# A change to a kernel

A Trainium2 kernel in Tile for eight cores. Each change is traced through the code before it is run; then its result is given, and at the end why.

## The inputs

From the reference program:

~~~python
kernel_name = 'mk_metaformer_d1_conv_nchw256_r4_0c400a'
_drawn_inputs = setup_float32
def setup_float32(seed: int=0):
    np.random.seed(seed)
    _w = jnp.asarray
    def _rec_inputs():
        import jax
        import jax.numpy as jnp
        _gk = jax.random.key(0)
        x = -0.0003957 + 1 * jax.random.normal(jax.random.fold_in(_gk, 1), (16, 64, 56, 56), jnp.float32)
        return x
    x = _rec_inputs()
    def _L0_conv_setup():
        import jax, jax.numpy as jnp
        import numpy as np
        B, C, H, W = (16, 64, 56, 56)
        K = 7
        G = 16
        RR = 4
        CR = C // RR
        EPS = 1e-05
        key = jax.random.key(0)
        ks = jax.random.split(key, 7)
        s1 = 1.0 / np.sqrt(C)
        s2 = 1.0 / np.sqrt(CR)
        return {'x': jax.random.normal(ks[0], (B, C, H, W), jnp.float32), 'w1': jax.random.uniform(ks[1], (CR, C), jnp.float32, -s1, s1), 'b1': jax.random.uniform(ks[2], (CR,), jnp.float32, -s1, s1), 'gamma': jnp.ones((CR,), jnp.float32), 'beta': jnp.zeros((CR,), jnp.float32), 'w2': jax.random.uniform(ks[3], (K * K * G, CR), jnp.float32, -s2, s2), 'b2': jax.random.uniform(ks[4], (K * K * G,), jnp.float32, -s2, s2)}
    _L0_conv_all = _L0_conv_setup()
    _L0_conv_in = {k: v for k, v in _L0_conv_all.items() if k in ('w1', 'b1', 'gamma', 'beta', 'w2', 'b2')}
    del _L0_conv_all
    def _L0_ffn_setup():
        import jax, jax.numpy as jnp
        import numpy as np
        TOP_K = 2
        key = jax.random.key(0)
        ks = jax.random.split(key, 4)
        B, L, D, H, E = (8, 1024, 64, 256, 8)
        s = 0.02
        return {'x': jax.random.normal(ks[0], (B, L, D), jnp.float32), 'Wg': jax.random.normal(ks[1], (D, E), jnp.float32) * s, 'bg': jnp.zeros((E,), jnp.float32), 'W1': jax.random.normal(ks[2], (E, D, H), jnp.float32) * s, 'b1': jnp.zeros((E, H), jnp.float32), 'W2': jax.random.normal(ks[3], (E, H, D), jnp.float32) * s, 'b2': jnp.zeros((E, D), jnp.float32)}
    _L0_ffn_all = _L0_ffn_setup()
    _L0_ffn_in = {k: v for k, v in _L0_ffn_all.items() if k in ('Wg', 'bg', 'W1', 'b1', 'W2', 'b2')}
    del _L0_ffn_all
    return {'x': x, 'L0_conv_w1': _L0_conv_in['w1'], 'L0_conv_b1': _L0_conv_in['b1'], 'L0_conv_gamma': _L0_conv_in['gamma'], 'L0_conv_beta': _L0_conv_in['beta'], 'L0_conv_w2': _L0_conv_in['w2'], 'L0_conv_b2': _L0_conv_in['b2'], 'L0_ffn_Wg': _L0_ffn_in['Wg'], 'L0_ffn_bg': _L0_ffn_in['bg'], 'L0_ffn_W1': _L0_ffn_in['W1'], 'L0_ffn_b1': _L0_ffn_in['b1'], 'L0_ffn_W2': _L0_ffn_in['W2'], 'L0_ffn_b2': _L0_ffn_in['b2']}
def setup_float32(seed=0):
    import zlib
    import numpy as np
    out = dict(_drawn_inputs(seed))
    spreads = {'L0_conv_gamma': (1.0, 0.2),
     'L0_conv_beta': (0.0, 0.1),
     'L0_ffn_bg': (0.0, 0.496),
     'L0_ffn_b1': (0.0, 0.8),
     'L0_ffn_b2': (0.0, 0.368)}
    factors = {'L0_conv_b1': 8.0, 'L0_ffn_Wg': 2.804, 'L0_ffn_W1': 8.0, 'L0_ffn_W2': 7.475}
    for name, (base, spread) in spreads.items():
        noise = np.random.default_rng([zlib.crc32(name.encode()), seed]).standard_normal(out[name].shape)
        drawn = base * np.exp(spread * noise) if base else spread * noise
        out[name] = jnp.asarray(drawn.astype(out[name].dtype))
    for name, factor in factors.items():
        out[name] = (out[name] * factor).astype(out[name].dtype)
    return out
def setup_inputs():
    return {k: jnp.asarray(v).astype(jnp.bfloat16) for k, v in setup_float32(0).items()}
~~~

## The kernel

This version passes the check below.

~~~python
import numpy as np
import concourse.bass as bass
import concourse.tile as tile
from concourse import mybir
BF = mybir.dt.bfloat16
F32 = mybir.dt.float32
HF = mybir.dt.float16
ACT = mybir.ActivationFunctionType
ALU = mybir.AluOpType
AX = mybir.AxisListType
H = W = 56
PX = H * W
NB = 7
TS = 448
STEPS = (4, 8, 8, 8, 8, 8, 8, 4)
NS = len(STEPS)
H0 = [sum(STEPS[:s]) for s in range(NS)]
KK = 17
M7 = 7 * KK
WP = 62
ROW = WP * 128
def input_shard_spec():
    return {"x": (("core_a", "core_b", "hbm"), None, None, None)}
def _consts():
    c = np.zeros((128, 128 + 128 + 64 + 7 + 7 * 91 + M7), np.float32)
    o = 0
    blk = np.eye(64) - 1.0 / 64
    c[0:64, 0:64] = blk
    c[64:128, 64:128] = blk
    o = 128
    c[:, o : o + 128] = np.eye(128)
    o = 256
    c[0:64, o : o + 64] = np.eye(64)
    c[64:128, o : o + 64] = np.eye(64)
    o = 320
    for w in range(7):
        c[w * KK : (w + 1) * KK, o + w] = 1.0
    o = 327
    for w in range(7):
        for i in range(7):
            for j in range(7):
                c[i * 7 + j, o + w * 91 + i * 13 + w + j] = 1.0
    o = 327 + 637
    for w in range(7):
        for k in range(KK):
            c[k, o + w * KK + k] = 1.0
    sel = np.zeros((128, M7), np.float32)
    for w in range(7):
        for v in range(7):
            for k in range(KK):
                sel[w * KK + k, v * KK + k] = 1.0 / 56.0
    return c.astype(np.float16), sel
def kernel(tc: tile.TileContext, ins: dict, outs: list) -> None:
    nc = tc.nc
    x = ins["x"]
    out = outs[0]
    groups = [list(range(8))]
    cnp, selnp = _consts()
    cdram = nc.inline_tensor(cnp, name="k_consts")
    sdram = nc.inline_tensor(selnp, name="k_sel")
    zdram = nc.inline_tensor(np.zeros(8192, np.float16), name="k_zero")
    with (
        tc.tile_pool(name="const", bufs=1) as cp,
        tc.tile_pool(name="big", bufs=1) as bp,
        tc.tile_pool(name="work", bufs=2) as wp,
        tc.tile_pool(name="psum", bufs=1, space=bass.MemoryType.PSUM) as pp,
        tc.tile_pool(name="dram", bufs=1, space=bass.MemoryType.DRAM) as dp,
    ):
        with tc.manual_schedule(engines={mybir.EngineType.PE, mybir.EngineType.Activation, mybir.EngineType.DVE, mybir.EngineType.Pool, mybir.EngineType.SP}):
            V, S, G, P = nc.vector, nc.scalar, nc.gpsimd, nc.tensor
            x_sb = bp.tile([128, PX], BF, name="x_sb")
            xf = x[:, :, :, :].rearrange("i c h w -> (i c) (h w)")
            cst = cp.tile([128, cnp.shape[1]], HF, name="cst")
            S.dma_start(out=cst[:], in_=cdram[:, :])
            for q in range(4):
                n = PX // 4
                nc.sync.dma_start(out=x_sb[:, q * n : (q + 1) * n], in_=xf[:, q * n : (q + 1) * n])
            eps_ln = cp.tile([128, 1], F32, name="eps_ln")
            V.memset(eps_ln[:], 1e-6)
            eps_bn = cp.tile([128, 1], F32, name="eps_bn")
            V.memset(eps_bn[:], 1e-5)
            warm = cp.tile([128, 1], F32, name="warm")
            S.activation(warm[:], eps_bn[:], ACT.Sqrt)
            zt = cp.tile([128, 384], HF, name="zt")
            V.memset(zt[:], 0.0)
            s_w2 = cp.tile([49, 16, KK], BF, name="s_w2")
            S.dma_start(out=s_w2[:, :, 0:16], in_=ins["L0_conv_w2"][:, :].rearrange("(t g) k -> t g k", g=16))
            S.dma_start(out=s_w2[:, :, 16:17], in_=ins["L0_conv_b2"][:].rearrange("(t g k) -> t g k", g=16, k=1))
            sel_f = cp.tile([128, M7], F32, name="sel_f")
            S.dma_start(out=sel_f[:], in_=sdram[:, :])
            cen = cst[:, 0:128]
            idn = cst[:, 128:256]
            ii = cst[:, 256:320]
            sel7 = cst[:, 320:327]
            w1p = cp.tile([128, 7, M7], BF, name="w1p")
            V.memset(w1p[:], 0.0)
            gb = cp.tile([KK, 2], BF, name="gb")
            V.memset(gb[:, 0:1], 0.0)
            V.memset(gb[:, 1:2], 1.0)
            st = cp.tile([128, 2], F32, name="st")
            V.memset(st[:], 0.0)
            tnt = [cp.tile([128, 4, 2, 64], HF, name=f"tnt{v}") for v in range(2)]
            for v in range(2):
                V.memset(tnt[v][:, :, :, 63:64], 1.0)
            imt = [bp.tile([128, 8 * 8 * 128], HF, name=f"im{v}") for v in range(2)]
            for v in range(2):
                z = zdram[0:1]
                S.dma_start(out=imt[v][91:128, :], in_=bass.AP(z.tensor, z.offset, [[0, 37], [1, 8192]]))
            img_t = dp.tile([WP, WP, 128], HF, name="img_t")
            for a in (0, 59):
                G.dma_start(
                    out=img_t[a : a + 3, :, :].rearrange("w h c -> (w h c)").rearrange("(p f) -> p f", p=128),
                    in_=zt[:, 0:186],
                )
                G.dma_start(out=img_t[3:59, a : a + 3, :].rearrange("w h c -> w (h c)"), in_=zt[0:56, :])
            w1t = cp.tile([128, 16], BF, name="w1t")
            for i in range(2):
                G.dma_start(out=w1t[64 * i : 64 * i + 64, :], in_=ins["L0_conv_w1"][:, :].rearrange("k c -> c k"))
            G.dma_start(out=gb[0:16, 0:1], in_=ins["L0_conv_gamma"][:].rearrange("(k o) -> k o", o=1))
            G.dma_start(out=gb[0:16, 1:2], in_=ins["L0_conv_beta"][:].rearrange("(k o) -> k o", o=1))
            mhalf = cp.tile([128, 8], F32, name="mhalf")
            G.memset(mhalf[:], -0.5)
            w1s = cp.tile([128, 2048], HF, name="w1s")
            w1l = cp.tile([128, 2048], BF, name="w1l")
            w1r = cp.tile([128, 2048], BF, name="w1r")
            fw1 = ins["L0_ffn_W1"]
            for i in range(2):
                G.dma_start(
                    out=w1l[64 * i : 64 * i + 64, :].rearrange("c (e h) -> c e h", e=8),
                    in_=fw1[:, :, :].rearrange("e c h -> c e h"),
                )
            last = fw1[:, 63, :]
            G.dma_start(
                out=w1r[:].rearrange("c (e h) -> c e h", e=8),
                in_=bass.AP(last.tensor, last.offset, [[0, 128], [64 * 256, 8], [1, 256]]),
            )
            wgl = cp.tile([128, 2, 8], BF, name="wgl")
            wg = ins["L0_ffn_Wg"]
            for i in range(2):
                G.dma_start(out=wgl[64 * i : 64 * i + 64, 0, :], in_=wg[:, :])
            wgrow = wg[63, :]
            G.dma_start(out=wgl[:, 1, :], in_=bass.AP(wgrow.tensor, wgrow.offset, [[0, 128], [1, 8]]))
            b2bd = cp.tile([16, 128], BF, name="b2bd")
            G.memset(b2bd[:], 0.0)
            for i in range(2):
                G.dma_start(out=b2bd[8 * i : 8 * i + 8, 64 * i : 64 * i + 64], in_=ins["L0_ffn_b2"][:, :])
            w2s = cp.tile([128, 16, 64], BF, name="w2s")
            G.dma_start(out=w2s[:], in_=ins["L0_ffn_W2"][:, :, :].rearrange("e (a p) c -> p (e a) c", a=2))
            wgd = cp.tile([128, 8], F32, name="wgd")
            wgh = cp.tile([128, 16], HF, name="wgh")
            wglo = cp.tile([128, 16], HF, name="wglo")
            G.memset(wgh[:], 0.0)
            G.memset(wglo[:], 0.0)
            xnt = bp.tile([112, 28, 128], HF, name="xnt")
            xn = bp.tile([128, PX], HF, name="xn")
            hx = [pp.tile([128, 2, 512], F32, name=f"hx{v}", tag="h", bufs=2) for v in range(2)]
            yx = [pp.tile([128, 512], F32, name=f"yx{v}", tag="y", bufs=2) for v in range(2)]
            wx = pp.tile([128, 512], F32, name="wx", tag="w", bufs=1)
            xb = [hx[0][:, 0, :], hx[0][:, 1, :], hx[1][:, 0, :], hx[1][:, 1, :], yx[0][:], yx[1][:], wx[:]]
            ss = wp.tile([112, 56], F32, name="ssx", bufs=1)
            sd = wp.tile([112, 56], F32, name="sdx", bufs=1)
            rs = wp.tile([112, 56], F32, name="rsx", bufs=1)
            for b in range(NB):
                for j in range(4):
                    q = 4 * b + j
                    P.matmul(
                        xb[b][:112, j * 128 : (j + 1) * 128], x_sb[:, q * 112 : (q + 1) * 112], cen, start=True, stop=True
                    )
                sq = wp.tile([112, 512], F32, name="sq", bufs=3)
                S.activation(sq[:], xb[b][:112, :], ACT.Square)
                V.tensor_reduce(
                    out=ss[:, 8 * b : 8 * b + 8], in_=sq[:].rearrange("p (g c) -> p g c", c=64), axis=AX.X, op=ALU.add
                )
                if b in (2, 6):
                    f = slice(0, 24) if b == 2 else slice(24, 56)
                    S.activation(sd[:, f], ss[:, f], ACT.Sqrt, bias=eps_ln[:112, :], scale=1.0 / 64)
                    V.reciprocal(rs[:, f], sd[:, f])
            for i in range(7):
                V.tensor_copy(w1p[:, i, i * KK : i * KK + 16], w1t[:])
            for b in range(NB):
                V.tensor_tensor(
                    out=xnt[:, 4 * b : 4 * b + 4, :].rearrange("p j (i c) -> p (j i) c", i=2),
                    in0=xb[b][:112, :].rearrange("p (g c) -> p g c", c=64),
                    in1=rs[:, 8 * b : 8 * b + 8].unsqueeze(2).broadcast_to([112, 8, 64]),
                    op=ALU.mult,
                )
                if b in (1, 4, 6):
                    b0 = {1: 0, 4: 2, 6: 5}[b]
                    nb = b + 1 - b0
                    for h2 in range(2):
                        nc.sync.dma_start(
                            out=img_t[3:59, 3 + 8 * b0 + h2 : 3 + 8 * b0 + h2 + 8 * nb - 1 : 2, :],
                            in_=xnt[56 * h2 : 56 * h2 + 56, 4 * b0 : 4 * b + 4, :],
                        )
                for j in range(4):
                    P.matmul(
                        xb[b][:, j * 112 : (j + 1) * 112], xnt[:, 4 * b + j, :], idn[0:112, 0:112], start=True, stop=True
                    )
                S.copy(xn[:, b * TS : (b + 1) * TS], xb[b][:, 0:TS])
            ims = {}
            def load_im(s):
                rb, h0 = STEPS[s], H0[s]
                im = imt[s % 2]
                for wb in range(8):
                    src = img_t[7 * wb : 7 * wb + 13, h0 : h0 + rb + 6, :]
                    nc.sync.dma_start(
                        out=im[0:91, wb * rb * 128 : (wb + 1) * rb * 128],
                        in_=bass.AP(src.tensor, src.offset, [[128, 7], [ROW, 13], [1, rb * 128]]),
                    )
            load_im(0)
            load_im(1)
            bns = cp.tile([128, 2, 6], F32, name="bns")
            r_ps = []
            for i in range(2):
                ps = pp.tile([128, 512], F32, name="ps_r", tag="y", bufs=2)
                for w in range(7):
                    P.matmul(
                        ps[:M7, 0:448], w1p[64 * i : 64 * i + 64, w, :],
                        xn[64 * i : 64 * i + 64, w : w + 447 * 7 + 1 : 7], start=w == 0, stop=w == 6,
                    )
                V.bn_stats(bns[:M7, i, :], ps[:M7, 0:448])
                r_ps.append(ps)
            mv = cp.tile([128, 2], F32, name="mv")
            V.bn_aggr(mv[:M7, :], bns[:M7, :, :])
            V.tensor_copy(st[:M7, 0:1], mv[:M7, 0:1])
            V.scalar_tensor_tensor(
                out=st[:M7, 1:2], in0=mv[:M7, 0:1], scalar=mv[:M7, 0:1], in1=mv[:M7, 1:2], op0=ALU.mult, op1=ALU.add
            )
            stall = cp.tile([128, 8, 2], F32, name="stall")
            with tc.collective(replica_groups=groups, shared_outs=[stall[:]], sems=1) as cc:
                (recv,) = cc.sems
                inc = cc.remote_dma_broadcast_einops(stall[:], st[:], remote_sem=recv, repeat="R p f -> S p R f")
                cc.wait_inc(recv, inc, acquire=[stall[:]])
            tw = cp.tile([128, 16, 128], HF, name="tw")
            V.memset(tw[:], 0.0)
            for w in range(7):
                ps = pp.tile([128, 2, 512], F32, name="ps_tw", tag="h", bufs=2)
                P.matmul(
                    ps[:91, 0, 0 : 16 * KK], cst[0:49, 327 + w * 91 : 327 + (w + 1) * 91],
                    s_w2[:].rearrange("t g k -> t (g k)"), start=True, stop=True,
                )
                S.copy(tw[0:91, :, w * KK : (w + 1) * KK], ps[:91, 0, 0 : 16 * KK].rearrange("p (g k) -> p g k", g=16))
            ps = pp.tile([128, 512], F32, name="ps_gb", tag="m", bufs=1)
            P.matmul(ps[:M7, 0:2], cst[0:KK, 327 + 637 : 327 + 637 + M7], gb[:], start=True, stop=True)
            gbr = cp.tile([128, 2], F32, name="gbr")
            V.tensor_copy(gbr[:M7, :], ps[:M7, 0:2])
            V.tensor_tensor(out=w1s[:], in0=w1l[:], in1=w1r[:], op=ALU.subtract)
            V.tensor_tensor(out=wgd[:], in0=wgl[:, 0, :], in1=wgl[:, 1, :], op=ALU.subtract)
            for i in range(2):
                p = slice(64 * i, 64 * i + 64)
                f = slice(8 * i, 8 * i + 8)
                V.tensor_copy(wgh[p, f], wgd[p, :])
                V.tensor_tensor(out=wglo[p, f], in0=wgd[p, :], in1=wgh[p, f], op=ALU.subtract)
            for i in range(2):
                G.dma_start(
                    out=w1s[64 * i + 63 : 64 * i + 64, :],
                    in_=ins["L0_ffn_b1"][:, :].rearrange("(o e) h -> o (e h)", o=1),
                )
                G.dma_start(
                    out=wgh[64 * i + 63 : 64 * i + 64, 8 * i : 8 * i + 8],
                    in_=ins["L0_ffn_bg"][:].rearrange("(o e) -> o e", o=1),
                )
            sts = cp.tile([128, 2], F32, name="sts")
            V.tensor_reduce(out=sts[:], in_=stall[:].rearrange("p r f -> p f r"), axis=AX.X, op=ALU.add)
            ps = pp.tile([128, 512], F32, name="ps_st", tag="m", bufs=1)
            P.matmul(ps[:M7, 0:2], sel_f[:M7, :], sts[:M7, :], start=True, stop=True)
            tot = cp.tile([128, 2], F32, name="tot")
            V.tensor_copy(tot[:M7, :], ps[:M7, 0:2])
            bnp = cp.tile([128, 6], F32, name="bnp")
            var, sdb, rsd, sca, nms, shf = (bnp[:M7, j : j + 1] for j in range(6))
            V.tensor_tensor(out=nms, in0=tot[:M7, 0:1], in1=tot[:M7, 0:1], op=ALU.mult)
            V.tensor_tensor(out=var, in0=tot[:M7, 1:2], in1=nms, op=ALU.subtract)
            V.tensor_scalar(out=var, in0=var, scalar1=0.0, scalar2=None, op0=ALU.max)
            S.activation(sdb, var, ACT.Sqrt, bias=eps_bn[:M7, :], scale=1.0)
            V.reciprocal(rsd, sdb)
            V.tensor_tensor(out=sca, in0=gbr[:M7, 0:1], in1=rsd, op=ALU.mult)
            V.tensor_tensor(out=nms, in0=tot[:M7, 0:1], in1=sca, op=ALU.mult)
            V.tensor_tensor(out=shf, in0=gbr[:M7, 1:2], in1=nms, op=ALU.subtract)
            r_sb = bp.tile([128, 2, TS], F32, name="r_sb")
            for s0 in (0, 1, NS - 1):
                rb = STEPS[s0]
                n = NS - 2 if s0 == 1 else 1
                for i in range(2):
                    f = slice(8 * H0[s0], 8 * (H0[s0] + n * rb))
                    S.activation(
                        r_sb[:M7, i, f].rearrange("p (s w h) -> p s w h", w=8, h=rb),
                        r_ps[i][:M7, f].rearrange("p (s h w) -> p s w h", w=8, h=rb),
                        ACT.Relu, bias=shf, scale=sca,
                    )
            S.activation(warm[:], eps_bn[:], ACT.Gelu)
            prods, x2s, tns, wts, wbcs, gtss, hss = {}, {}, {}, {}, {}, {}, {}
            def conv(s, j):
                rb = STEPS[s]
                if j == 0:
                    prods[s] = wp.tile([M7, 64, 128], HF, name="prod", bufs=2)
                nc_ = 64 // rb
                nbk = 64 // nc_
                i, cb = divmod(j, nbk)
                imv = imt[s % 2][:, 0 : 8 * rb * 128].rearrange("p (a c) -> p a c", c=128)
                y = pp.tile([128, 512], F32, name="y", tag="y", bufs=2)
                yv = y[:, :].rearrange("p (a c) -> p a c", c=nc_)
                for gi in range(nc_ // 4):
                    c0 = nc_ * cb + 4 * gi
                    P.matmul(
                        yv[:, :, 4 * gi : 4 * gi + 4], tw[:, c0 // 4, :], imv[:, :, 64 * i + c0 : 64 * i + c0 + 4],
                        start=True, stop=True,
                    )
                o = 8 * H0[s]
                V.tensor_tensor(
                    out=prods[s][:, 0 : 8 * rb, 64 * i + nc_ * cb : 64 * i + nc_ * cb + nc_], in0=yv[:M7],
                    in1=r_sb[:M7, i, o : o + 8 * rb].unsqueeze(2).broadcast_to([M7, 8 * rb, nc_]),
                    op=ALU.mult,
                )
            chunks = {8: (0, 128, 256, 320), 4: (0, 96)}
            ln = {}
            def combine(s, part):
                rb = STEPS[s]
                if part == 0:
                    ln["px2"] = pp.tile([128, 512], F32, name="px2", tag="m", bufs=1)
                    P.matmul(ln["px2"][:, 0 : W * rb], idn, x_sb[:, W * H0[s] : W * (H0[s] + rb)], start=True, stop=False)
                px2 = ln["px2"]
                for wb in range(2 * part, 2 * part + 2):
                    for h in range(rb):
                        P.matmul(
                            px2[:, h * W + wb * 7 : h * W + wb * 7 + 7], prods[s][:, wb * rb + h, :], sel7[:M7, :],
                            start=False, stop=wb == 7 and h == rb - 1,
                        )
            def x2_copy(s):
                n = W * STEPS[s]
                x2s[s] = wp.tile([128, TS], HF, name="x2", bufs=3)
                S.copy(x2s[s][:, 0:n], ln["px2"][:, 0:n])
            def ln_center(s):
                pc = ln["pc"] = pp.tile([128, 512], F32, name="pc", tag="m", bufs=1)
                for j, o in enumerate(chunks[STEPS[s]]):
                    P.matmul(pc[:, j * 128 : (j + 1) * 128], x2s[s][:, o : o + 128], cen, start=True, stop=True)
            def ln_square(s):
                sq = ln["sq"] = wp.tile([128, 512], F32, name="sq2")
                n = 64 * STEPS[s]
                S.activation(sq[:, 0:n], ln["pc"][:, 0:n], ACT.Square)
            def ln_stats(s):
                ss = wp.tile([128, 8], F32, name="ss")
                n = STEPS[s]
                V.tensor_reduce(
                    out=ss[:, 0:n], in_=ln["sq"][:, 0 : 64 * n].rearrange("p (g c) -> p g c", c=64), axis=AX.X, op=ALU.add
                )
                ve = wp.tile([128, 8], F32, name="ve")
                V.tensor_scalar(out=ve[:, 0:n], in0=ss[:, 0:n], scalar1=1.0 / 64, scalar2=1e-5, op0=ALU.mult, op1=ALU.add)
                ln["rs"] = wp.tile([128, 8], F32, name="rs")
                G.tensor_tensor(out=ln["rs"][:, 0:n], in0=ve[:, 0:n], in1=mhalf[:, 0:n], op=ALU.pow)
            def ln_apply(s):
                tt = tnt[s % 2]
                n = STEPS[s]
                V.tensor_tensor(
                    out=tt[:].rearrange("p j i c -> p (j i) c")[:, 0:n, 0:63],
                    in0=ln["pc"][:].rearrange("p (g c) -> p g c", c=64)[:, 0:n, 0:63],
                    in1=ln["rs"][:, 0:n].unsqueeze(2).broadcast_to([128, n, 63]),
                    op=ALU.mult,
                )
            def ln_back(s):
                tt = tnt[s % 2]
                ptn = ln["ptn"] = pp.tile([128, 512], F32, name="ptn", tag="m", bufs=1)
                for j, o in enumerate(chunks[STEPS[s]]):
                    P.matmul(
                        ptn[:, o : o + 128], tt[:, j, :, :].rearrange("p i c -> p (i c)"), idn,
                        start=True, stop=True,
                    )
            def tn_copy(s):
                tns[s] = wp.tile([128, TS], HF, name="tn", bufs=2)
                n = W * STEPS[s]
                S.copy(tns[s][:, 0:n], ln["ptn"][:, 0:n])
            def gates_mm(s):
                pg = ln["pg"] = pp.tile([128, 512], F32, name="pg", tag="y", bufs=2)
                for j, o in enumerate(chunks[STEPS[s]]):
                    for v, wt in enumerate((wgh, wglo)):
                        P.matmul(
                            pg[:, j * 16 : (j + 1) * 16], tns[s][:, o : o + 128], wt[:],
                            start=v == 0, stop=v == 1,
                        )
            def gtile(s, name, dt=F32, e=8):
                return wp.tile([128, 8, e], dt, name=name)[:, 0 : STEPS[s], :]
            def gates_a(s):
                n = STEPS[s]
                g = ln["g"] = gtile(s, "g")
                V.tensor_copy(g, ln["pg"][:, 0 : 8 * n].rearrange("p (g e) -> p g e", e=8))
                m1 = ln["m1"] = gtile(s, "m1", e=1)
                V.tensor_reduce(out=m1.rearrange("p g o -> p (g o)"), in_=g, axis=AX.X, op=ALU.max)
                msk = ln["msk"] = gtile(s, "msk")
                V.tensor_tensor(out=msk, in0=g, in1=m1.broadcast_to([128, n, 8]), op=ALU.is_equal)
            def gates_b(s):
                n = STEPS[s]
                g = ln["g"]
                g2 = gtile(s, "g2")
                V.scalar_tensor_tensor(out=g2, in0=ln["msk"], scalar=-1e30, in1=g, op0=ALU.mult, op1=ALU.add)
                m2 = ln["m2"] = gtile(s, "m2", e=1)
                V.tensor_reduce(out=m2.rearrange("p g o -> p (g o)"), in_=g2, axis=AX.X, op=ALU.max)
                sl = ln["sl"] = gtile(s, "sl")
                V.tensor_tensor(out=sl, in0=g, in1=m2.broadcast_to([128, n, 8]), op=ALU.is_ge)
                dm = ln["dm"] = gtile(s, "dm", e=1)
                G.tensor_tensor(out=dm, in0=ln["m1"], in1=m2, op=ALU.subtract)
            def gates_c(s):
                n = STEPS[s]
                th = gtile(s, "th", e=1)
                S.activation(th, ln["dm"], ACT.Tanh, scale=0.5)
                lo = gtile(s, "lo", e=1)
                G.tensor_scalar(out=lo, in0=th, scalar1=-0.5, scalar2=0.5, op0=ALU.mult, op1=ALU.add)
                msk, sl = ln["msk"], ln["sl"]
                G.tensor_tensor(out=msk, in0=msk, in1=th.broadcast_to([128, n, 8]), op=ALU.mult)
                G.tensor_tensor(out=sl, in0=sl, in1=lo.broadcast_to([128, n, 8]), op=ALU.mult)
                wd = ln["wd"] = gtile(s, "wd", HF)
                G.tensor_tensor(out=wd, in0=sl, in1=msk, op=ALU.add)
            def gates_t(s):
                pw = ln["pw"] = pp.tile([128, 512], F32, name="pw", tag="y", bufs=2)
                for j, o in enumerate(chunks[STEPS[s]]):
                    P.matmul(
                        pw[:16, o : o + 128], ln["wd"][:, 2 * j : 2 * j + 2, :].rearrange("p i e -> p (i e)"),
                        idn, start=True, stop=True,
                    )
            def gates_w(s):
                n = W * STEPS[s]
                wt = wts[s] = wp.tile([16, TS], HF, name="wt", bufs=3)
                S.copy(wt[:, 0:n], ln["pw"][:16, 0:n])
                wdr = dp.tile([16, n], HF, name=f"wdr{s}")
                G.dma_start(out=wdr[:], in_=wt[:, 0:n])
                wbc = wbcs[s] = wp.tile([128, 4, 2, TS], HF, name="wbc", bufs=2)
                for i in range(2):
                    for par in range(2):
                        base = wdr[8 * i + par : 8 * i + par + 7, :]
                        G.dma_start(
                            out=wbc[64 * par : 64 * par + 64, :, i, 0:n],
                            in_=bass.AP(base.tensor, base.offset, [[0, 64], [2 * n, 4], [1, n]]),
                        )
            def up_mm(s, j):
                n = W * STEPS[s]
                m = TS // n
                ph = pp.tile([128, 2, 512], F32, name="ph", tag="h", bufs=2)
                for u in range(m):
                    c0 = (j * m + u) * 128
                    for i in range(2):
                        P.matmul(
                            ph[:, i, u * n : u * n + n], w1s[64 * i : 64 * i + 64, c0 : c0 + 128],
                            tns[s][64 * i : 64 * i + 64, 0:n], start=True, stop=True,
                        )
                hss[s, j] = ph
            def gelu(s, j):
                n = W * STEPS[s]
                m = TS // n
                hh = wp.tile([128, 2, TS], HF, name="hh", bufs=13)
                S.activation(hh[:], hss[s, j][:, :, 0:TS], ACT.Gelu)
                for u in range(m):
                    hss[s, j * m + u, "h"] = hh[:, :, u * n : u * n + n]
            def down(s, p, i):
                n = W * STEPS[s]
                if i == 0:
                    gtss[s, p] = wp.tile([128, 2, TS], HF, name="gt", bufs=7)
                elif n < TS:
                    return
                py = pp.tile([128, 512], F32, name="py", tag="w", bufs=1)
                ims_ = (i,) if n == TS else (0, 1)
                for v, im in enumerate(ims_):
                    for ch in range(2):
                        for par in range(2):
                            P.matmul(
                                py[64 * par : 64 * par + 64, v * n : v * n + n], w2s[:, (2 * p + par) * 2 + ch, :],
                                hss[s, 4 * p + 2 * par + ch, "h"][:, im, :], start=ch == 0, stop=ch == 1,
                            )
                V.tensor_tensor(
                    out=gtss[s, p][:, ims_[0] : ims_[-1] + 1, 0:n],
                    in0=py[:, 0:TS].rearrange("p (v n) -> p v n", n=n),
                    in1=wbcs[s][:, p, ims_[0] : ims_[-1] + 1, 0:n], op=ALU.mult,
                )
            evs = {}
            def acc(s):
                n = W * STEPS[s]
                pa = ln["pa"] = pp.tile([128, 512], F32, name="pa", tag="m", bufs=1)
                P.matmul(pa[:, 0:n], idn, x2s[s][:, 0:n], start=True, stop=False)
                P.matmul(pa[:, 0:n], b2bd[:], wts[s][:, 0:n], start=False, stop=False)
                for p in range(4):
                    for i in range(2):
                        P.matmul(pa[64 * i : 64 * i + 64, 0:n], ii, gtss[s, p][:, i, 0:n], start=False, stop=p == 3)
            def emit(s):
                n = W * STEPS[s]
                ot = wp.tile([128, TS], BF, name="ot", bufs=2)[:, 0:n]
                S.copy(ot, ln["pa"][:, 0:n])
                evt = wp.tile([128, 8 * TS], BF, name="ev", bufs=3)
                ev = evs[s] = evt[:, 0 : 8 * n].rearrange("p (r f) -> p r f", f=n)
                with tc.collective(replica_groups=groups, shared_outs=[ev], sems=1) as cc:
                    (recv,) = cc.sems
                    inc = cc.remote_dma_broadcast_einops(ev, ot, remote_sem=recv, repeat="R p f -> S p R f")
                    cc.wait_inc(recv, inc, acquire=[ev])
            def store(s):
                nc.sync.dma_start(
                    out=out[:, :, H0[s] : H0[s] + STEPS[s], :].rearrange("(r i) c h w -> (i c) r (h w)", i=2), in_=evs[s]
                )
            for it in range(-2, NS + 1):
                fs, l, c, a = it, it + 1, it + 2, it - 1
                ok = lambda s: 0 <= s < NS
                for j in range(16):
                    if j == 0 and ok(c + 1) and c >= 1:
                        load_im(c + 1)
                    if ok(l) and 1 <= j <= 4:
                        combine(l, j - 1)
                    if ok(fs) and j == 2:
                        gates_t(fs)
                    if ok(l) and j == 13:
                        gates_mm(l)
                    if ok(l) and j == 14:
                        gates_a(l)
                    if ok(c) and j % (8 // STEPS[c]) == 0:
                        conv(c, j * STEPS[c] // 8)
                    if j % 2 == 1:
                        d = (j - 9) // 2 if j >= 9 else (j + 7) // 2
                        ds = fs if j >= 9 else a
                        if ok(ds):
                            down(ds, d // 2, d % 2)
                    if ok(l):
                        if j == 6:
                            ln_center(l)
                        if j == 8:
                            ln_stats(l)
                        if j == 10:
                            ln_apply(l)
                        if j == 11:
                            ln_back(l)
                        if j == 15:
                            gates_b(l)
                    if ok(a) and j == 13:
                        acc(a)
                    if ok(a - 1) and j == 4:
                        store(a - 1)
                    if ok(fs) and j % (8 // STEPS[fs]) == 0:
                        u = j * STEPS[fs] // 8
                        gelu(fs, u)
                        if u + 2 < 2 * STEPS[fs]:
                            up_mm(fs, u + 2)
                    if j >= 14 and ok(l):
                        up_mm(l, j - 14)
                    if ok(l):
                        if j == 5:
                            x2_copy(l)
                        if j == 7:
                            ln_square(l)
                        if j == 12:
                            tn_copy(l)
                    if ok(fs):
                        if j == 0:
                            gates_c(fs)
                        if j == 3:
                            gates_w(fs)
                    if ok(a) and j == 14:
                        emit(a)
            store(NS - 1)
~~~

## The check

Each version is built for the chip and then run in the instruction-level simulator with its race detector on. The run must end, and the outputs must be finite and agree with the reference within bounds. A version can fail by a data race, a semaphore race, a deadlock, NaN or inf, wrong values, a read of memory that it has not written, or a refusal by the build. The simulator fills memory that was never written with NaN and refuses most reads of bytes that still belong to an earlier tile. Tile gives a tile its slot at its first write; tiles of one tag take their slots in the order in which the code first writes them, while other ready work may be reordered; a deadlock over slots is found when the kernel is built.

## Change 1, to the kernel above

~~~diff
--- before.py
+++ after.py
@@ -319,7 +319,7 @@
                     ln["px2"] = pp.tile([128, 512], F32, name="px2", tag="m", bufs=1)
                     P.matmul(ln["px2"][:, 0 : W * rb], idn, x_sb[:, W * H0[s] : W * (H0[s] + rb)], start=True, stop=False)
                 px2 = ln["px2"]
-                for wb in range(2 * part, 2 * part + 2):
+                for wb in range(4 * part, 4 * part + 4):
                     for h in range(rb):
                         P.matmul(
                             px2[:, h * W + wb * 7 : h * W + wb * 7 + 7], prods[s][:, wb * rb + h, :], sel7[:M7, :],
@@ -334,7 +334,7 @@
                 for j, o in enumerate(chunks[STEPS[s]]):
                     P.matmul(pc[:, j * 128 : (j + 1) * 128], x2s[s][:, o : o + 128], cen, start=True, stop=True)
             def ln_square(s):
-                sq = ln["sq"] = wp.tile([128, 512], F32, name="sq2")
+                sq = ln["sq"] = wp.tile([128, 512], F32, name="sq2", bufs=1)
                 n = 64 * STEPS[s]
                 S.activation(sq[:, 0:n], ln["pc"][:, 0:n], ACT.Square)
             def ln_stats(s):
@@ -444,17 +444,17 @@
             def gelu(s, j):
                 n = W * STEPS[s]
                 m = TS // n
-                hh = wp.tile([128, 2, TS], HF, name="hh", bufs=13)
+                hh = wp.tile([128, 2, TS], HF, name="hh", bufs=15)
                 S.activation(hh[:], hss[s, j][:, :, 0:TS], ACT.Gelu)
                 for u in range(m):
                     hss[s, j * m + u, "h"] = hh[:, :, u * n : u * n + n]
             def down(s, p, i):
                 n = W * STEPS[s]
                 if i == 0:
-                    gtss[s, p] = wp.tile([128, 2, TS], HF, name="gt", bufs=7)
+                    gtss[s, p] = wp.tile([128, 2, TS], HF, name="gt", bufs=6)
                 elif n < TS:
                     return
-                py = pp.tile([128, 512], F32, name="py", tag="w", bufs=1)
+                py = pp.tile([128, 512], F32, name="py", tag="y", bufs=2) if s >= NS - 2 else pp.tile([128, 512], F32, name="py", tag="w", bufs=1)
                 ims_ = (i,) if n == TS else (0, 1)
                 for v, im in enumerate(ims_):
                     for ch in range(2):
@@ -481,7 +481,7 @@
                 n = W * STEPS[s]
                 ot = wp.tile([128, TS], BF, name="ot", bufs=2)[:, 0:n]
                 S.copy(ot, ln["pa"][:, 0:n])
-                evt = wp.tile([128, 8 * TS], BF, name="ev", bufs=3)
+                evt = wp.tile([128, 8 * TS], BF, name="ev", bufs=2)
                 ev = evs[s] = evt[:, 0 : 8 * n].rearrange("p (r f) -> p r f", f=n)
                 with tc.collective(replica_groups=groups, shared_outs=[ev], sems=1) as cc:
                     (recv,) = cc.sems
@@ -491,61 +491,71 @@
                 nc.sync.dma_start(
                     out=out[:, :, H0[s] : H0[s] + STEPS[s], :].rearrange("(r i) c h w -> (i c) r (h w)", i=2), in_=evs[s]
                 )
-            for it in range(-2, NS + 1):
-                fs, l, c, a = it, it + 1, it + 2, it - 1
-                ok = lambda s: 0 <= s < NS
-                for j in range(16):
-                    if j == 0 and ok(c + 1) and c >= 1:
-                        load_im(c + 1)
-                    if ok(l) and 1 <= j <= 4:
-                        combine(l, j - 1)
-                    if ok(fs) and j == 2:
-                        gates_t(fs)
-                    if ok(l) and j == 13:
-                        gates_mm(l)
-                    if ok(l) and j == 14:
-                        gates_a(l)
-                    if ok(c) and j % (8 // STEPS[c]) == 0:
-                        conv(c, j * STEPS[c] // 8)
-                    if j % 2 == 1:
-                        d = (j - 9) // 2 if j >= 9 else (j + 7) // 2
-                        ds = fs if j >= 9 else a
-                        if ok(ds):
-                            down(ds, d // 2, d % 2)
-                    if ok(l):
-                        if j == 6:
-                            ln_center(l)
-                        if j == 8:
-                            ln_stats(l)
-                        if j == 10:
-                            ln_apply(l)
-                        if j == 11:
-                            ln_back(l)
-                        if j == 15:
-                            gates_b(l)
-                    if ok(a) and j == 13:
-                        acc(a)
-                    if ok(a - 1) and j == 4:
-                        store(a - 1)
-                    if ok(fs) and j % (8 // STEPS[fs]) == 0:
-                        u = j * STEPS[fs] // 8
-                        gelu(fs, u)
-                        if u + 2 < 2 * STEPS[fs]:
-                            up_mm(fs, u + 2)
-                    if j >= 14 and ok(l):
-                        up_mm(l, j - 14)
-                    if ok(l):
-                        if j == 5:
-                            x2_copy(l)
-                        if j == 7:
-                            ln_square(l)
-                        if j == 12:
-                            tn_copy(l)
-                    if ok(fs):
-                        if j == 0:
-                            gates_c(fs)
-                        if j == 3:
-                            gates_w(fs)
-                    if ok(a) and j == 14:
-                        emit(a)
-            store(NS - 1)
+            ev_at = {}
+            def at(g, ph, fn, *args):
+                ev_at.setdefault((g, ph), []).append((fn, args))
+            C, F, E = [], [], []
+            g = 0
+            for s in range(NS):
+                C.append(g)
+                g += STEPS[s]
+                E.append(g)
+            lnorm = dict(comb=(0, 1), x2=(1, "z"), cen=2, sq=(2, "z"), st=(3, "d"), ap=4, bk=5, tn=(5, "m"), gm=6, ga=6, gb=7, gc=8, gt=9, gw=(9, "z"))
+            lfast = dict(comb=(0, 0), x2=(0, "z"), cen=1, sq=(1, "m"), st=(1, "z"), ap=2, bk=3, tn=(3, "m"), gm=4, ga=4, gb=4, gc=5, gt=6, gw=(6, "m"))
+            units = {}
+            for s in range(NS):
+                t, e = (lfast, E[s] + 3) if s == NS - 1 else (lnorm, E[s])
+                for part in range(2):
+                    at(e + t["comb"][part], "b", combine, s, part)
+                at(e + t["x2"][0], t["x2"][1], x2_copy, s)
+                at(e + t["cen"], "a", ln_center, s)
+                at(e + t["sq"][0], t["sq"][1], ln_square, s)
+                at(e + t["st"][0], t["st"][1], ln_stats, s)
+                at(e + t["ap"], "z", ln_apply, s)
+                at(e + t["bk"], "a", ln_back, s)
+                at(e + t["tn"][0], t["tn"][1], tn_copy, s)
+                at(e + t["gm"], "a", gates_mm, s)
+                at(e + t["ga"], "z", gates_a, s)
+                at(e + t["gb"], "z", gates_b, s)
+                at(e + t["gc"], "m", gates_c, s)
+                at(e + t["gt"], "a", gates_t, s)
+                at(e + t["gw"][0], t["gw"][1], gates_w, s)
+                f = E[s] + 8 if s < NS - 1 else E[s - 1] + 16
+                F.append(f)
+                nu = 2 * STEPS[s]
+                per = 1 if s == 0 else 2
+                for u in range(nu):
+                    units.setdefault(f + u // per, []).append((s, u))
+                for d in range(8):
+                    if s < NS - 2:
+                        gd = f + 5 + d
+                    elif s == NS - 2:
+                        gd = f + 5 + d // 2
+                    else:
+                        gd = f + 1 + d // 2
+                    at(gd, "c", down, s, d // 2, d % 2)
+                ga = f + 14 if s < NS - 2 else f + 9 if s == NS - 2 else f + 5
+                at(ga, "c", acc, s)
+                at(ga, "z", emit, s)
+                at(ga + 3, "s", store, s)
+                for j in range(nu):
+                    at(C[s] + j // 2, "k", conv, s, j)
+                if s >= 2:
+                    at(C[s - 1], "s", load_im, s)
+            end = max(g for g, _ in ev_at)
+            for g in range(end + 1):
+                def run(ph):
+                    for fn, args in ev_at.get((g, ph), ()):
+                        fn(*args)
+                for ph in "sadkbc":
+                    run(ph)
+                us = units.get(g, [])
+                for n, u in enumerate(us):
+                    if n == 1:
+                        run("m")
+                    gelu(*u)
+                if len(us) < 2:
+                    run("m")
+                for u in units.get(g + 1, []):
+                    up_mm(*u)
+                run("z")
~~~

### Trace

1. Hunks in diff order.
- `combine`: the wb range becomes `4 * part` to `4 * part + 4`. It touches `px2` (tag "m") and `prods`.
- `ln_square`: `sq2` goes from the pool's two slots to one.
- `gelu`: tag `hh` goes from 13 to 15 slots.
- `down`: tag `gt` goes from 7 to 6 slots. `py` takes tag "y" for s = 6, 7 and "w" otherwise.
- `emit`: tag `ev` goes from 3 to 2 slots.
- Main loop: it is replaced by the tables `ev_at` and `units`, run group by group. Phase order is s, a, d, k, b, c, then gelus with m, then `up_mm`, then z.

2. Tables. C = 0, 4, 12, 20, 28, 36, 44, 52 and E = 4, 12, 20, 28, 36, 44, 52, 56. F = 12, 20, 28, 36, 44, 52, 60, and then 68 for s = 7. Units of s=0 run at groups 12 to 19, one each. Those of s=1 run at 20 to 27, two each; those of s=6 at 60 to 67; those of s=7 at 68 to 71. No group has more than two units, so `if n == 1: run("m")` or `if len(us) < 2` runs m exactly once.

3. `combine`. Parts 0 and 1 cover wb 0..3 and 4..7, and `stop` falls at wb 7. All 8·rb row matmuls are issued. Does another "m" tile open between the two parts? Part 0 is at E and part 1 at E+1. `acc` lands at E+22, which is six groups after the E of two steps later. The tag order per step is px2 (E, E+1), pc (E+2), ptn (E+5), then an older step's pa (E+6), evacuated by `emit` in z. Near the end pa(4) is at 58, px2(7) at 59, ptn(7) at 62, pa(5) at 66, pa(6) at 69 and pa(7) at 73. Each predecessor's last reader is issued earlier. This closes.

4. Order within a step. `conv` finishes at E-1, `combine` starts at E, `x2_copy` is at E+1 z, and `ln_center` at E+2 a. The square is at E+2 z, stats at E+3 d, apply at E+4 z, back at E+5 a, and `tn_copy` at E+5 m. `gates_mm` is at E+6 a, `gates_a` at E+6 z, gb at E+7, gc at E+8, and gt and gw at E+9. The first `up_mm` is at the end of E+7, after `tns[s]` exists. For s=7 with e = 59, the chain ends with gw at 65 m, before `down(7, ...)` at 69.

5. Shared `ln` keys. Does step 7's early chain overwrite keys of step 6? Step 6 has gb at 59, gc at 60, gt at 61 and gw at 61. Step 7 writes `ln["g"]`, `"msk"` and `"dm"` at 63, `"wd"` at 64 and `"pw"` at 65. No key is replaced before its use. Within 63 z, `gates_a` is listed ahead of `gates_b`.

6. `hh` with 15 slots. Unit u of a full step needs the slot of the previous step's unit u+1. That unit is last read by `down` at f+6+2·((u+1)//4), against a gelu at f+8+u//2. For u=3 this is 8 against 9, for u=7 it is 10 against 11, and for u=11 it is 12 against 13. For u=15 the slot is the own step's unit 0, read until f+6 while the gelu is at f+7. Step 6 reads unit 0 at 65, and its unit 15 comes at 67. Step 7's unit u needs unit u+1 of step 6, at most unit 8, read at 67. All precede.

7. Does each `down` follow its gelus? For s=0, p runs at 17, 19, 21, 23 and its units 2p, 2p+1 at 12+2p, 13+2p. A full step's p=3 needs units 12 to 15 (f+6, f+7), and its downs are at f+11 and f+12. For s=6, p=3 is at 68 and the units end at 67. For s=7, p=0 is at 69 with units 0, 1 at 68, and p=3 is at 72 with units 6, 7 at 71. Four-row steps return on `elif n < TS`, having filled both images at i = 0.

8. `gt` with 6 slots. Step s holds 4 until `acc` at f+14, and step s+1 takes its first at f+13, making 5. At 65 and 66, step 6 takes p0 and p1 while step 5 holds 4. That is 6 at most, and acc(5) is listed first in 66 c. p2 comes at 67. It fits.

9. Other lifetimes. `x2` (3 slots): x2[4] is read by acc at 58, and x2[7] is written at 59 z. `wt` (3 slots): wt[4] is read at 58, and wt[7] is written at 65. `wbc` (2 slots): wbc[5] is last read at 64 c, and wbc[7] is written after 65 m. `tns` (2 slots): tns[5] is last read at 58, and tns[7] is written at 62. `prod` (2 slots): prods[5] is combined at 44 and 45, and prods[7] starts at 52. `load_im(s)` at C[s-1] follows the last conv of s-2 at C[s-1]-1.

10. Tag "y" is the tight place. At E+6, `pg` is written in a, two conv `y` tiles in k, and `gates_a` reads `pg` only in z. Does the second conv wait for `pg`? Its multiply precedes `gates_a` in the Vector order, so a strict rotation of two slots would form a cycle. Slots come from a free pool at first write, however. The first conv tile is freed by its own multiply, which precedes the second's, so the second conv takes that slot. The cycle does not form; the cost is lost double buffering. This rests on free-slot choice rather than rotation.

11. `pw` likewise holds one slot at E+9 until `gates_w` in z on the Scalar engine, which waits on no later conv. At 65, `pw(7)` is in a and two `py` tiles follow in c. The copy of `pw` in m waits for gelu(6, 10), whose `up_mm` was issued in group 64. No cycle arises. Convs end at 55, so `py` in "y" meets no conv. Banks stay at h 4, y 2, w 1 and m 1, which is eight.

12. `py` flags. The par halves are partitions 0..63 and 64..127, hence separate quadrants. Each start/stop group finishes before the next starts in the same quadrant, so the bank-wide clearing that the Trainium skill states in "PSUM — Partial Sum Buffer" costs no partial sum.

13. `ev` with 2 slots. Emits are at 26, 34, 42, 50, 58, 66, 69, 73, and stores three groups later. ev[6] at 69 reuses ev[4], stored at 61. ev[7] at 73 reuses ev[5], stored at 69. Could a faster core write a peer's slot before its store? `shared_outs=[ev]` makes the collective hand-shake through ready signals, which follow the slot's release. All cores issue in one order, so no cross-core cycle appears.

14. Space falls per partition: +3584 (`hh`), -1792 (`gt`), -7168 (`ev`), -2048 (`sq2`). `sq2` with one slot: the square is at E+2 and its reduce at E+3, a step apart from the next. No new operand kind is introduced.

15. Forecast: a pass. The riskiest new access is the second conv's `y` write at E+6 while `pg` is still unread. It closes by the first conv's multiply, `in0=yv[:M7]`, freeing a slot ahead of it. The remaining doubt is a deadlock there if slots rotate.

Verdict before the run: it passes the check (chance of passing: 77 in 100).

### Result

The version passed the check.

## Why change 1 passed

A near version deadlocked:

~~~text
concourse.bass_interp.DeadlockException: Deadlock detected!
Tile pa_2608 (needed by I-2609, InstMatmult from kernel.py::475) is waiting for a slot of tag 'm' of pool 'psum' (bufs=1); all of that tag's slots are held by px2_2574.
If the tiles on a line above must be live at the same time, raise bufs= for their tag or give some of them another tag.
Core 0, ins I-2610, InstMatmult from kernel.py::476 deadlocked waiting for instruction I-2609, InstMatmult from kernel.py::475 to start in instruction I-2610
Core 0, ins I-2611, InstMatmult from kernel.py::479 deadlocked waiting for instruction I-2610, InstMatmult from kernel.py::476 to start in instruction I-2611
[cut]
~~~

From that version to this one:

~~~diff
--- before.py
+++ after.py
@@ -505,5 +505,5 @@
             units = {}
             for s in range(NS):
-                t, e = (lfast, E[s] + 2) if s == NS - 1 else (lnorm, E[s])
+                t, e = (lfast, E[s] + 3) if s == NS - 1 else (lnorm, E[s])
                 for part in range(2):
                     at(e + t["comb"][part], "b", combine, s, part)
~~~

Tag "m" has one slot, so each of its tiles must be read out before the next is first written. The place that the differing line moves is group 58 to 59. `acc(4)` runs at F[4] + 14 = 58 in phase c, and `emit(4)` evacuates `pa` in 58 z. With `(lfast, E[s] + 3)`, e = 59, so `px2` of step 7 opens at 59 b, after `pa` has its reader.

With `E[s] + 2`, e = 58. Then `combine(7, 0)` and `combine(7, 1)` open and fill `px2` in 58 b, and `acc(4)` needs the slot in 58 c. The only reader of `px2`, `x2_copy(7)`, is in 58 z. There `emit` of step 4 was registered earlier, so `S.copy(ot, ln["pa"][:, 0:n])` stands ahead of it on ScalarE. That copy needs `pa`, `pa` needs the slot, and the slot needs `x2_copy`: a cycle. The message names the tag and both tiles: `pa_2608` waits while `px2_2574` holds 'm'. That these are steps 4 and 7 is likely, by the schedule.

The deciding rule comes from the message and the code: one slot, with its release queued behind its waiter's reader.

On a chip. No chip run of this version is shown, and a pass in the simulator leaves that open.

The trace in hindsight. Step 3 decided it: "pa(4) is at 58, px2(7) at 59" is the exact one-group margin that the near version removes. It did not spell out the z-phase order, with `emit(4)` ahead of `x2_copy(7)`, that makes the earlier placement a cycle. No step's conclusion proves false on recount. Step 6's offset of unit u+1 does not fit step 1, which follows only eight `hh` tiles of step 0: there unit u, from 7 to 14, needs step 0's unit u-7, which is also read earlier. Step 15 ranked the "y" tag as riskiest, while the near version broke in "m". The pass settles the doubt of step 10 for this build: `pg` and the two conv tiles did not deadlock. Step 10 rested on free-slot choice, and step 13 on a hand-shake whose code is not printed.

To carry over. When a software pipeline is rescheduled over a one-slot PSUM tag, list each tile's first write and last reader by group and phase, including the registration order inside a phase. Check that no tile opens between another's opening and its reader on an in-order engine.
